# A change to a kernel

A Trainium2 kernel in Tile. Each change is traced through the code before it is run; then its result is given, and at the end why.

## The inputs

From the reference program:

~~~python
kernel_name = 'mk_gnn_resnorm_d1_gnn_r8_2c994b'
~~~

The reference program's inputs, by name, type and shape:

~~~text
x: float32 [6250, 64]
src: int32 [206250]
dst: int32 [206250]
edge_attr_64: float32 [206250, 64]
L0_gnn_u: float32 [1, 16]
L0_gnn_W1a: float32 [128, 128]
L0_gnn_b1a: float32 [128]
L0_gnn_W1b: float32 [64, 128]
L0_gnn_b1b: float32 [64]
L0_gnn_W2a: float32 [128, 128]
L0_gnn_b2a: float32 [128]
L0_gnn_W2b: float32 [64, 128]
L0_gnn_b2b: float32 [64]
L0_gnn_Wr: float32 [64, 128]
L0_gnn_br: float32 [64]
~~~

## The kernel

This version passes the check below. Parts that the changes do not touch are left out, as marked.

~~~python
from contextlib import ExitStack
import concourse.bass as bass
import concourse.tile as tile
from concourse import mybir
from concourse._compat import with_exitstack
from concourse.masks import make_identity
F32 = mybir.dt.float32
BF16 = mybir.dt.bfloat16
I32 = mybir.dt.int32
U16 = mybir.dt.uint16
AF = mybir.ActivationFunctionType
ALU = mybir.AluOpType
PSUM = bass.MemoryType.PSUM
DRAM = bass.MemoryType.DRAM
P = 128
EPS = 1e-5
GRP = 52
SUB = 4
RUNS = 4
RED = 8
# ... lines 21 to 39 left out
):
    nc = tc.nc
    N, D = x.shape
    H = w1aT.shape[1]
    E = src.shape[0]
    NT = E // P
    NB = N // P + 1
    assert E % P == 0 and N % P != 0 and 2 * D == P and H == P
    NS = -(-(NT + NB) // (RUNS * RED)) * RUNS * RED
    RUN = NS // RUNS
    NPAD = NS - NT
    W = D + 2
    const = ctx.enter_context(tc.tile_pool(name="const", bufs=1))
    dram = ctx.enter_context(tc.tile_pool(name="dram", bufs=1, space=DRAM))
    rows = dram.tile([P * NS, W], F32, name="rows")
# ... lines 55 to 69 left out
    before = const.tile([P, P], F32, name="before")
    nc.vector.tensor_scalar(before, diff_i, 0.0, None, op0=ALU.is_gt)
# ... lines 72 to 134 left out
        nc.vector.scalar_tensor_tensor(idx, a, float(NS), b, op0=ALU.mult, op1=ALU.add)
    with tc.tile_pool(name="sort", bufs=1) as sp, tc.tile_pool(name="sort_ps", bufs=1, space=PSUM) as spp:
# ... lines 137 to 149 left out
        ps = spp.tile([P, 2, NB], F32, name="cnt_ps")
# ... lines 151 to 168 left out
        part_f = sp.tile([P, 1], F32, name="part_f")
        nc.vector.tensor_copy(part_f, part_i)
        nc.vector.tensor_scalar(lastidx, last, part_f, None, op0=ALU.add)
        pads = sp.tile([P, NB], F32, name="pads")
        nc.vector.scalar_tensor_tensor(pads, tiles, float(P), total, op0=ALU.mult, op1=ALU.subtract)
# ... lines 174 to 201 left out
    with (
        tc.tile_pool(name="slot", bufs=2) as slp,
        tc.tile_pool(name="slot1", bufs=1) as slp1,
        tc.tile_pool(name="orow", bufs=2) as op,
        tc.tile_pool(name="ew", bufs=3) as ew,
        tc.tile_pool(name="eps", bufs=2, space=PSUM) as eps_p,
    ):
# ... lines 209 to 211 left out
        def slots(c0, c1):
            n = c1 - c0
            was, now = running[state["i"]], running[1 - state["i"]]
            state["i"] = 1 - state["i"]
            slot = slp1.tile([P, n], F32, name="slot", padded_shape=[P, CH * GRP])
            for b in range(NB):
                mask = slp.tile([P, n], U16, name="mask", padded_shape=[P, CH * GRP])
                nc.vector.tensor_scalar(mask, hi[:, c0:c1], float(b), None, op0=ALU.is_equal)
                scan = slp.tile([P, n], F32, name="scan", padded_shape=[P, CH * GRP])
                nc.vector.tensor_tensor_scan(
                    scan, one16[:, :n], mask, was[:, b : b + 1], op0=ALU.mult, op1=ALU.add
                )
                if b == 0:
                    nc.vector.tensor_copy(slot, scan)
                else:
                    nc.vector.copy_predicated(slot, mask, scan)
                if c1 < NT:
                    nc.scalar.copy(now[:, b : b + 1], scan[:, n - 1 : n])
            slot_i = slp1.tile([P, n], I32, name="slot_i", padded_shape=[P, CH * GRP])
            nc.vector.tensor_copy(slot_i, slot)
            to_rows(rowidx[:, c0:c1], slot_i, n, slp1)
        def scatter(idx, data):
            s = nc.gpsimd.indirect_dma_start(
                out=rows,
                out_offset=bass.IndirectOffsetOnAxis(ap=idx, axis=0),
                in_=data,
                in_offset=None,
            )
            tc.declare_no_dep(s.ins, group="slots", reason="each slot is written once")
            tc.add_to_no_dep_group("slots", s.ins)
# ... lines 242 to 292 left out
    with (
        tc.tile_pool(name="rd", bufs=3) as rp,
        tc.tile_pool(name="rd_ps", bufs=6, space=PSUM) as rpp,
    ):
        was = None
        for t0 in range(0, RUN, RED):
            rt = rp.tile([P, RUNS, RED, W], F32, name="rt")
            nc.sync.dma_start(rt, rows_v[:, :, t0 : t0 + RED, :])
            oh = rp.tile([P, RUNS, RED, P], F32, name="oh")
# ... lines 302 to 308 left out
            for j in range(RED):
                ps = rpp.tile([P, RUNS, D + 1], F32, name="sum_ps")
# ... lines 311 to 314 left out
                else:
                    for r in range(RUNS):
                        t = r * RUN + t0 + j
                        nc.vector.scalar_tensor_tensor(
                            acc[:, r, j, :], was[:, r, :], keep[:, t : t + 1], ps[:, r, :],
                            op0=ALU.mult, op1=ALU.add,
# ... lines 321 to 324 left out
    with (
        tc.tile_pool(name="node1", bufs=1) as n1,
        tc.tile_pool(name="nw", bufs=3) as nw,
        tc.tile_pool(name="nw_ps", bufs=2, space=PSUM) as nps,
    ):
# ... lines 330 to 336 left out
        for r in range(RUNS - 1):
            part = n1.tile([P, NB, D + 1], F32, name="part")
            nc.vector.tensor_tensor(
# ... lines 340 to 342 left out
                op=ALU.mult,
# ... lines 344 to 350 left out
        for b0 in range(0, NB, SUB):
# ... lines 352 to 355 left out
            nc.vector.tensor_tensor(
                zin[:, bs, D:], agg[:, bs, :D], rc[:, bs, None].to_broadcast([P, n, D]), op=ALU.mult
# ... lines 358 to 377 left out
            st = nw.tile([P, SUB, 6], F32, name="st")
# ... lines 379 to 384 left out
        for b in range(NB):
            nc.vector.tensor_scalar(
                y[:, b, :], y[:, b, :], mv[:, b, 0:1], rstd[:, b : b + 1], op0=ALU.subtract, op1=ALU.mult
# ... lines 388 to 390 left out
NG = 13
# ... lines 392 to 402 left out
SUMS, TILES = 3, 12
SEG = 9
# ... lines 405 to 410 left out
LEAD = 2
JOIN, QUAD, QROWS = 3, 4, 3
JOIN_FROM, JOIN_TO = 5, 104
# ... lines 414 to 440 left out
):
    nc = tc.nc
    D, N = xT.shape
    H = w1aT.shape[1]
    NT = srcT.shape[1]
    E = NT * P
    NB = N // P + 1
    NGR = NT // NG
    REM = N - (NB - 1) * P
    NE = len(EPOCHS)
    W = H + 2
    BLK = NG
    HALF = -(-NB // 2)
    T = BLK + 1
    DIR = BLK - JOIN
    TJ = T + 1
    order = order_of(NGR)
    assert NT % NG == 0 and NGR == sum(EPOCHS) and HEAD % BLK == 0 and sorted(order) == list(range(NGR))
    class Epoch:
        pass
    class Step:
        def __init__(self, epoch, at, lo, hi):
            self.epoch, self.at, self.lo, self.hi = epoch, at, lo, hi
    def joined(k):
        return JOIN_FROM <= k < JOIN_TO
    def by_bin(of_bin, of_rest):
        return [of_bin] * (NB - 1) + [of_rest]
    def edges_of(b, n, first=0):
        tiles = sum(DIR if joined(k) else BLK for k in range(first, first + n))
# ... lines 470 to 475 left out
    def quads_of(b, n):
        nodes = min(N, (b + 1) * P) - b * P
        mean = JOIN * P * nodes * (1 / N - 1 / E)
        n = sum(joined(k) for k in range(n))
        return nodes, n * (mean + (QUAD - 1) / 2) / QUAD, SPREAD * (n * (mean + (QUAD * QUAD - 1) / 12)) ** 0.5 / QUAD
    def quads_low(b, n):
        _, mean, dev = quads_of(b, n)
        return max(0, int(mean - dev)) * QUAD // P
    def own_of(b, nodes, k, lo, hi_):
        g = order[k]
        return max(
            0, min((g + hi_ / BLK) * N / NGR, b * P + nodes) - max((g + lo / BLK) * N / NGR, b * P)
        )
    epochs, at_blk = [], 0
    for e, n in enumerate(EPOCHS):
# ... lines 491 to 495 left out
        def top_of(b):
            nodes, mean, dev = edges_of(b, n, ep_.first)
            own = sum(own_of(b, nodes, k, JOIN if joined(k) else 0, BLK) for k in blks)
            rest = E % N if b == NB - 1 and NGR - 1 in taken else 0
# ... lines 500 to 503 left out
        for t in FULL if e == 0 else ():
            at = next(k for k in range(n) if low_of(0, k) >= t)
            hi_ = by_bin(t, low_of(NB - 1, at))
            ep_.steps.append(Step(ep_, at, lo, hi_))
# ... lines 508 to 512 left out
    qep = Epoch()
    qep.first, qep.end = JOIN_FROM, JOIN_TO
    assert JOIN_TO == EPOCHS[0]
    def quads_top(b):
        nodes, mean, dev = quads_of(b, qep.end)
        own = sum(own_of(b, nodes, k, 0, JOIN) for k in range(qep.first, qep.end))
        return -(-int(mean + (own + 2 * SPREAD) / QUAD + dev + 1) * QUAD // P)
    qep.cap = by_bin(max(quads_top(b) for b in range(NB - 1)), quads_top(NB - 1))
    qep.low = by_bin(quads_low(0, qep.end), quads_low(NB - 1, qep.end))
    qep.steps, lo = [], by_bin(0, 0)
    for t in FULLQ:
        at = next(k for k in range(qep.end + 1) if quads_low(0, k) >= t)
        hi_ = by_bin(t, quads_low(NB - 1, at))
        qep.steps.append(Step(qep, at, lo, hi_))
        lo = hi_
    assert all(a <= b for a, b in zip(lo, qep.low))
    qep.steps.append(Step(qep, qep.end, lo, qep.cap))
    QSTRIDE = max(qep.cap) * P // QUAD
    NQ = NB * QSTRIDE
    for ep_ in epochs:
        ep_.name, ep_.masked, ep_.stride = "", True, None
    qep.name, qep.masked = "q", False
    PADT = max(c - l for ep_ in epochs[:BUFS] for c, l in zip(ep_.cap, ep_.low))
    PADT = max(PADT, max(c - l for c, l in zip(qep.cap, qep.low)))
    STRIDE = max(epochs[0].cap) * P
    for e, ep_ in enumerate(epochs[BUFS:]):
        assert all(a >= b for a, b in zip(epochs[e % BUFS].cap, ep_.cap))
    const = ctx.enter_context(tc.tile_pool(name="fconst", bufs=1))
    dram = ctx.enter_context(tc.tile_pool(name="fdram", bufs=1, space=DRAM))
    buffers = [dram.tile([NB * STRIDE, W], F32, name=f"rows{i}") for i in range(BUFS)]
    for e, ep_ in enumerate(epochs):
        ep_.rows = buffers[e % BUFS]
    qep.rows = dram.tile([(NQ + P) * QUAD, W], F32, name="quads")
    relt = dram.tile([NGR, NG * P], BF16, name="relt")
    ytab = dram.tile([NB * P, H], F32, name="ytab")
    by_edge = ctx.enter_context(ExitStack())
    ep = by_edge.enter_context(tc.tile_pool(name="fedge", bufs=1))
    base_i = const.tile([1, NGR], I32, name="base_i")
    nc.sync.dma_start(base_i, first.rearrange("(o g) -> o g", o=1))
    rt_all = ep.tile([P, READS, RD * W], F32, name="rt")
    rts = [rt_all[:, i, :].rearrange("p (t f) -> p t f", f=W) for i in range(READS)]
    def lent(i, n):
        return rt_all.rearrange("p i f -> p (i f)")[:, i : i + n]
    src_i = lent(0, NT).bitcast(I32)
# ... lines 557 to 578 left out
    nc.gpsimd.iota(iota_i, pattern=[[1, P]], base=0, channel_multiplier=0)
    diff_i = const.tile([P, P], I32, name="diff_i")
    nc.gpsimd.iota(diff_i, pattern=[[1, P]], base=0, channel_multiplier=-1)
    eye_b = const.tile([P, P], F32, name="eye_b")
    nc.vector.tensor_scalar(eye_b, diff_i, 0.0, BIG, op0=ALU.is_equal, op1=ALU.mult)
# ... lines 584 to 586 left out
    nc.gpsimd.iota(part_i, pattern=[[0, 1]], base=0, channel_multiplier=1)
    part_f = const.tile([P, 1], F32, name="part_f")
    nc.vector.tensor_copy(part_f, part_i)
    nc.gpsimd.memset(near[: D + 1], 1.0)
    for e, ep_ in enumerate(epochs):
        ep_.tot = const.tile([P, 2 * HALF], F32, name=f"tot{e}")
    win_i = const.tile([1, NGR], I32, name="win_i")
    nc.vector.tensor_scalar(win_i, base_i, float(N - WIN), None, op0=ALU.min)
# ... lines 595 to 597 left out
    def bins(c0, c1):
# ... lines 599 to 605 left out
    padrow = const.tile([P, PADT * W], F32, name="padrow")
# ... lines 607 to 609 left out
    shared = const.tile([P, QROWS * QUAD * W + JOIN * QUAD * P], F32, name="shared")
    part = const.tile([P, NB, H + 1], F32, name="part")
    with (
        tc.tile_pool(name="orow", bufs=1) as op,
        tc.tile_pool(name="oh", bufs=3) as ohp,
        tc.tile_pool(name="node", bufs=4) as nodep,
        tc.tile_pool(name="cps", bufs=1, space=PSUM) as cpp,
        tc.tile_pool(name="slotp", bufs=1, space=PSUM) as slpp,
        tc.tile_pool(name="sps", bufs=2, space=PSUM) as spp,
        tc.tile_pool(name="hps", bufs=3, space=PSUM) as hp,
    ):
        by_slot = ctx.enter_context(ExitStack())
        rp = by_slot.enter_context(tc.tile_pool(name="rhs", bufs=1))
        slp = by_slot.enter_context(tc.tile_pool(name="slot", bufs=2))
        slp1 = by_slot.enter_context(tc.tile_pool(name="slot1", bufs=1))
        slm = by_slot.enter_context(tc.tile_pool(name="joinp", bufs=3))
        orows = [op.tile([P, BLK, W + 1], F32, name=f"orow{i}") for i in range(ROWS)]
        mrows = [
            shared[:, i * QUAD * W : (i + 1) * QUAD * W].rearrange("p (r f) -> p r f", f=W) for i in range(QROWS)
        ]
        join_oh = shared[:, QROWS * QUAD * W :][:, : JOIN * QUAD * P].rearrange("p (t q) -> p t q", t=JOIN)
# ... lines 631 to 635 left out
        dst_i = lent(2 * NT, NG * P)[:NGR].bitcast(I32)
        rel = lent(2 * NT + NG * P, NG * P // 2)[:NGR].bitcast(BF16)
        out_of = const.tile([P, 2], F32, name="out_of")
        nc.vector.memset(out_of, 0.0)
        at_i = const.tile([NGR, 1], I32, name="at_i")
        at_f = const.tile([NGR, 1], F32, name="at_f")
        def load_x():
            half = NB // 2 * P
# ... lines 644 to 646 left out
            nc.sync.dma_start(zT[:D, :half], xT[:, :half])
            nc.sync.dma_start(zT[:D, half:N], xT[:, half:])
# ... lines 649 to 651 left out
        def places_in_windows():
            nc.vector.tensor_scalar(at_f, at_i, float(N - WIN), None, op0=ALU.min)
            nc.vector.tensor_scalar(rel, dst_i, at_f, None, op0=ALU.subtract)
            nc.sync.dma_start(relt, rel)
        yv = ytab.rearrange("(b p) h -> p b h", p=P)
        def y_rows(b_lo, b_hi):
            for b0 in range(b_lo, b_hi, SUB):
                n = min(SUB, b_hi - b0)
                ps = hp.tile([P, SUB, H], F32, name="h_ps")
                for j in range(n):
                    b = b0 + j
                    nc.tensor.matmul(
                        ps[:, j, :], zT[: D + 1, b * P : (b + 1) * P], w1x_t, start=True, stop=True
                    )
                nc.scalar.copy(part[:, b0 : b0 + n, :H], ps[:, :n, :])
# ... lines 667 to 669 left out
        steady = cpp.tile([P, 512], F32, name="ramp")
        ramp = steady[:, :P]
        nc.vector.tensor_copy(ramp, iota_i)
        in_win = steady[:, P : P + 1]
        nc.vector.tensor_scalar(in_win, part_f, float(-D), None, op0=ALU.add)
        words = steady[:, P + 2 : P + 2 + HALF * TJ]
        on = words.bitcast(BF16)
        def starts_at(joint):
# ... lines 678 to 684 left out
            else:
                v = words[:, : HALF * T]
# ... lines 687 to 692 left out
        nc.vector.scalar_tensor_tensor(
            before_w, diff_i, 0.0, eye_b, op0=ALU.is_gt, op1=ALU.add
        )
        state = {"rt": 0, "bad": 3}
        bins(0, HEAD)
        cnt = slpp.tile([P, 2, 512], F32, name="cnt_ps")
        near_f = cnt[:, 1, 448 : 448 + NEAR]
        z_ps = steady[:, P + 2 + HALF * TJ :][:, :JOIN]
        assert DIR % 2 == 0 and DIR + JOIN == BLK == 13
        nc.vector.tensor_scalar(
            near_f[D:, :], near_i[D:, :], float(N - WIN), in_win[D:, :], op0=ALU.min, op1=ALU.add
        )
        none_b = const.tile([P, 2 * HALF], BF16, name="none_b")
        nc.vector.memset(none_b, 0.0)
        NBAD = 14 + 5 * NE + 2 * len(FULL) + 2 * len(FULLQ)
        bad = const.tile([P, NBAD], F32, name="bad")
        nc.vector.memset(bad, 0.0)
        early = const.tile([P, 2 * HALF], F32, name="early")
        quad_ramp = const.tile([P, QUAD, P], F32, name="quad_ramp")
        cumq = const.tile([P, 2 * HALF], F32, name="cumq")
        bases = [const.tile([P, 2 * HALF + 2], F32, name=f"bases{i}") for i in range(2)]
        most_q = const.tile([P, 1], F32, name="most_q")
        qplace = const.tile([P, 1], F32, name="qplace")
        qidx = const.tile([P, JOIN_TO], I32, name="qidx")
        def join_consts():
            for g in range(QUAD):
                nc.vector.tensor_scalar(
                    quad_ramp[:, g, :], ramp, float(QUAD), BIG + g, op0=ALU.mult, op1=ALU.add
                )
            nc.vector.tensor_scalar(
                cumq, ramp[:, : 2 * HALF], float(QSTRIDE), float(-NQ), op0=ALU.mult, op1=ALU.add
            )
            for t in bases:
                nc.vector.memset(t, 0.0)
            nc.vector.memset(most_q, 0.0)
            nc.vector.tensor_scalar(qplace, part_f, float(NQ), None, op0=ALU.add)
        def quads_now(t):
            nc.vector.scalar_tensor_tensor(
                t, ramp[:, : 2 * HALF], float(-QSTRIDE), cumq, op0=ALU.mult, op1=ALU.add
            )
            nc.vector.tensor_scalar(t, t, float(NQ), float(QUAD), op0=ALU.add, op1=ALU.mult)
        places = {}
        def place(lo, hi_):
            if (lo, hi_) not in places:
                places[lo, hi_] = const.tile([P, hi_ - lo], F32, name=f"place{lo}_{hi_}")
                for t0, n in tiles_of(lo, hi_):
                    at = slp.tile([P, 1], F32, name="at")
                    nc.vector.tensor_scalar(at, part_f, float(n), float(t0 * P), op0=ALU.mult, op1=ALU.add)
                    nc.vector.tensor_scalar(
                        places[lo, hi_][:, t0 - lo : t0 - lo + n], ramp[:, :n], at, None, op0=ALU.add
                    )
# ... lines 744 to 756 left out
        def wrong(tot, tiles, sign, pool):
            for b0, b1 in ((0, NB - 1), (NB - 1, NB)):
                if tiles[b0] > 0:
                    over = pool.tile([P, NB], F32, name="over")
                    nc.vector.tensor_scalar(
                        over[:, b0:b1], tot[:, b0:b1], float(tiles[b0] * P), None, op0=sign, op1=ALU.add,
                        accum_out=bad[:, state["bad"] :][:, :1],
# ... lines 764 to 772 left out
        def bins_of(k):
            ep_ = epoch_of[k]
            c0 = k * BLK
            if joined(k):
                return bins_joined(k, ep_, c0)
            if k == JOIN_TO:
                starts_at(False)
            oh = slp.tile([P, 2 * HALF * T], BF16, name="bins", padded_shape=[P, 2 * HALF * TJ])
            had = slp.tile([P, 2 * HALF * T], BF16, name="had", padded_shape=[P, 2 * HALF * TJ])
            by_bin = oh.rearrange("p (b t) -> p b t", t=T)
            was = none_b if k == ep_.first else state["had"][:, :, BLK]
            nc.vector.tensor_tensor(by_bin[:, :, 0], was, on[:, : 2 * HALF * T].rearrange("p (b t) -> p b t", t=T)[:, :, 1], op=ALU.mult)
            nc.vector.tensor_tensor(
                by_bin[:, :, 1:],
                ramp[:, : 2 * HALF, None].to_broadcast([P, 2 * HALF, BLK]),
                hi[:, None, c0 : c0 + BLK].to_broadcast([P, 2 * HALF, BLK]),
                op=ALU.is_equal,
            )
            nc.vector.tensor_tensor_scan(had, on[:, : 2 * HALF * T], oh, 0.0, op0=ALU.mult, op1=ALU.add)
            oh, had = (v.rearrange("p (b t) -> p b t", t=T) for v in (oh, had))
            state["had"] = hads[k] = had
            return oh, had
        def bins_joined(k, ep_, c0):
            oh = slp.tile([P, 2 * HALF * TJ], BF16, name="bins")
            had = slp.tile([P, 2 * HALF * TJ], BF16, name="had")
            by_bin = oh.rearrange("p (b t) -> p b t", t=TJ)
# ... lines 799 to 801 left out
            if joined(k - 1):
                nc.vector.tensor_tensor(
                    by_bin[:, :, 0 : DIR + 2 : DIR + 1], state["had"][:, :, DIR : DIR + 2],
                    one[:, :, None].to_broadcast([P, 2 * HALF, 2]), op=ALU.mult,
                )
            else:
                nc.vector.tensor_tensor(by_bin[:, :, 0], state["had"][:, :, BLK], one, op=ALU.mult)
                nc.vector.memset(by_bin[:, :, DIR + 1], 0.0)
            for t0, c, n in ((1, c0 + JOIN, DIR), (DIR + 2, c0, JOIN)):
                nc.vector.tensor_tensor(
                    by_bin[:, :, t0 : t0 + n],
                    ramp[:, : 2 * HALF, None].to_broadcast([P, 2 * HALF, n]),
                    hi[:, None, c : c + n].to_broadcast([P, 2 * HALF, n]),
                    op=ALU.is_equal,
                )
            nc.vector.tensor_tensor_scan(had, on, oh, 0.0, op0=ALU.mult, op1=ALU.add)
            oh, had = (v.rearrange("p (b t) -> p b t", t=TJ) for v in (oh, had))
            state["had"] = hads[k] = had
            return oh, had
        def counts_of(oh, had):
            t = oh.shape[2]
            ps = cnt
            for i in range(2):
                v = ps[:, i, : HALF * t].rearrange("p (b t) -> p b t", t=t)
                b = slice(i * HALF, (i + 1) * HALF)
                nc.tensor.matmul(v, one_w, had[:, b, :], start=True, stop=False)
                nc.tensor.matmul(v[:, :, : t - 1], before_w, oh[:, b, 1:], start=False, stop=True)
            return ps
        def slots(k, ps):
            ep_ = epoch_of[k]
            c0 = k * BLK
            at = (k - ep_.first) % SEG * BLK
            if at == 0:
                m = min(ep_.end - k, SEG) * BLK
                state["bin"] = slp1.tile([P, SEG * BLK], F32, name="bin_at")[:, :m]
                nc.vector.tensor_scalar(
                    state["bin"], hi[:, c0 : c0 + m], float(STRIDE), -BIG, op0=ALU.mult, op1=ALU.add
                )
            t, j0 = (TJ, JOIN) if joined(k) else (T, 0)
            n = BLK - j0
            v = ps[:, :, : HALF * t].rearrange("p i (b t) -> p i b t", t=t)
            row = slp.tile([P, T], F32, name="row")[:, :n]
            nc.vector.tensor_reduce(
                row, v[:, :, :, :n].rearrange("p i b t -> p t i b"), axis=mybir.AxisListType.XY, op=ALU.max
            )
            def by_now(t):
                nc.vector.tensor_copy(t.rearrange("p (i b) -> p i b", i=2), v[:, :, :, n])
            nc.vector.scalar_tensor_tensor(
                rowidx[:, k % RING * BLK + j0 : (k % RING + 1) * BLK], row, BIG + STRIDE - 1,
                state["bin"][:, at + j0 : at + BLK], op0=ALU.min, op1=ALU.add,
            )
            if joined(k):
                quads(k, v)
            if k + 1 == EARLY:
                by_now(early)
                wrong(early, epochs[0].low, ALU.is_gt, slp)
            for st in ep_.steps[:-1]:
                if k + 1 == st.at:
                    full = slp1.tile([P, 2 * HALF], F32, name="full")
                    by_now(full)
                    wrong(full, st.hi, ALU.is_lt, slp)
            if k + 1 == ep_.end:
                by_now(ep_.tot)
                unused(ep_)
                if (ep_.end - ep_.first) * BLK > 255:
                    most = slp.tile([P, 2 * HALF], F32, name="most")
                    nc.vector.tensor_scalar(
                        most, hads[k][:, :, n], 255.5, None, op0=ALU.is_gt, op1=ALU.add,
                        accum_out=bad[:, state["bad"] :][:, :1],
                    )
                    state["bad"] += 1
        offs, qtot = {}, const.tile([P, 2 * HALF], F32, name="qtot")
        def quads(k, v):
            base = bases[k % 2]
            of_bin = v[:, :, :, TJ - 1]
            n_i = slp1.tile([P, 2 * HALF], I32, name="n_i")
            nc.vector.tensor_scalar(
                n_i.rearrange("p (i b) -> p i b", i=2), of_bin, float(QUAD - 1), None, op0=ALU.add
            )
            nc.vector.tensor_scalar(n_i, n_i, 512 - QUAD, None, op0=ALU.bitwise_and)
            nc.vector.tensor_tensor_scan(
                base[:, 1 : 2 * HALF + 1], ones[:, : 2 * HALF], n_i, 0.0, op0=ALU.mult, op1=ALU.add
            )
            at = slp1.tile([P, 2, HALF, JOIN], F32, name="at_q")
            nc.vector.tensor_tensor(
                at, v[:, :, :, DIR + 1 : DIR + 1 + JOIN],
                base[:, : 2 * HALF].rearrange("p (i b) -> p i b", i=2)[:, :, :, None].to_broadcast([P, 2, HALF, JOIN]),
                op=ALU.add,
            )
            nc.vector.tensor_reduce(z_ps, at.rearrange("p i b t -> p t i b"), axis=mybir.AxisListType.XY, op=ALU.max)
            off = offs[k] = slm.tile([P, 2 * HALF], F32, name="off_q")
            nc.vector.scalar_tensor_tensor(
                off, base[:, : 2 * HALF], -1.0 / QUAD, cumq, op0=ALU.mult, op1=ALU.add
            )
            nc.vector.scalar_tensor_tensor(cumq, n_i, 1.0 / QUAD, cumq, op0=ALU.mult, op1=ALU.add)
            nc.vector.tensor_max(most_q, most_q, base[:, 2 * HALF : 2 * HALF + 1])
            if k + 1 == EARLY:
                now = slp1.tile([P, 2 * HALF], F32, name="full")
                quads_now(now)
                wrong(now, qep.low, ALU.is_gt, slp)
            for st in qep.steps[:-1]:
                if k + 1 == st.at:
                    now = slp1.tile([P, 2 * HALF], F32, name="full")
                    quads_now(now)
                    wrong(now, st.hi, ALU.is_lt, slp)
            if k + 1 == qep.end:
                quads_now(qtot)
                over = slp.tile([P, 1], F32, name="over_q")
                nc.vector.tensor_scalar(
                    over, most_q, float(QUAD * P), None, op0=ALU.is_gt, op1=ALU.add,
                    accum_out=bad[:, state["bad"] :][:, :1],
# ... lines 913 to 915 left out
        def join_marks(k):
            m = joins[k] = join_oh
            nc.vector.tensor_tensor(
                m, quad_ramp.rearrange("p g q -> p (g q)")[:, None, :].to_broadcast([P, JOIN, QUAD * P]),
                z_ps[:, :, None].to_broadcast([P, JOIN, QUAD * P]), op=ALU.is_equal,
            )
        def join(k):
            orow, mrow, m = orows[k % ROWS], mrows[k % QROWS], joins.pop(k)
            of = slm.tile([P, 1], F32, name="of_q")
            for g0 in range(0, QUAD, 2):
                ps = hp.tile([P, 2, W + 1], F32, name="h_ps")
                for i in range(2):
                    w = W + 1 if g0 + i == 0 else W
                    for t in range(JOIN):
                        nc.tensor.matmul(
                            ps[:, i, :w], m[:, t, (g0 + i) * P : (g0 + i + 1) * P], orow[:, t, :w],
                            start=t == 0, stop=t == JOIN - 1,
                        )
# ... lines 934 to 943 stand in the diff
            )
        def group(g):
            rhs = rhss[g % EDGES]
            if g < NEAR:
                all_of = dst[g * NG * P : (g + 1) * NG * P].rearrange("(o e) -> o e", o=1)
                s = nc.sync.dma_start(rhs[D:, :].bitcast(I32), all_of.to_broadcast([WIN, NG * P]))
                edges(g)
                with tc.issue_after(s.ins):
                    w = nc.sync.value_load(win_i[0:1, g : g + 1], min_val=0, max_val=N - WIN)
                nc.sync.dma_start(near[:D, g, :], xT[:, bass.ds(w, WIN)])
                return rhs, None, mv[g % MV]
            edges(g)
            half = NG * P // 2
            rel = rhs[D:, :].bitcast(BF16).rearrange("p (h e) -> p h e", h=2)[:, :, half:]
            s = nc.sync.dma_start(
                rel, relt[g : g + 1, :].rearrange("o (h e) -> o h e", h=2).to_broadcast([WIN, 2, half])
# ... lines 960 to 965 left out
        def columns(g):
            rhs, rel, _ = made[g]
            if g < NEAR:
                nc.vector.tensor_tensor(
                    rhs[D:, :], rhs[D:, :].bitcast(I32), near_f[D:, g : g + 1].to_broadcast([WIN, NG * P]),
                    op=ALU.is_equal,
                )
                return
            nc.vector.tensor_tensor(
                rhs[D:, :].rearrange("p (h e) -> p h e", h=2), rel,
                in_win[D:, :, None].to_broadcast([WIN, 2, NG * P // 2]), op=ALU.is_equal,
            )
        def window(g):
            ps = hp.tile([P, H], F32, name="h_ps")
            nc.tensor.matmul(ps[D:, :], near[: D + 1, g, :], w1x_t, start=True, stop=True)
            nc.scalar.copy(mv[g % MV][D:, :], ps[D:, :])
        made = {}
        done = {}
        def hidden(k, parts):
            orow = orows[k % ROWS]
            rhs, _, m = made[k]
            for k0, n in parts:
                ps = hp.tile([P, SUB, H], F32, name="h_ps")
                for j in range(n):
                    c = k0 + j
                    done[k, c] = nc.tensor.matmul(
                        ps[:, j, :], rhs[:, c * P : (c + 1) * P], m, start=True, stop=True
                    ).ins.name
                nc.scalar.activation(orow[:, k0 : k0 + n, :H], ps[:, :n, :], AF.Relu)
        def scatter(k):
            ep_ = epoch_of[k]
            e, orow = epochs.index(ep_), orows[k % ROWS]
            j0 = JOIN if joined(k) else 0
            if joined(k):
                s = nc.gpsimd.indirect_dma_start(
                    out=qep.rows.rearrange("(q r) f -> q (r f)", r=QUAD),
                    out_offset=bass.IndirectOffsetOnAxis(ap=qidx[:, k : k + 1], axis=0),
# ... lines 1003 to 1009 left out
                if k < EARLY:
                    tc.declare_no_dep(s.ins, group="qcleared", reason="no edge has these slots yet")
                if k == EARLY:
                    for c in qcleared:
                        tc.add_manual_dep(
                            s.ins, c.name,
                            mybir.DependencyInfo(mybir.DependencyClass.Sync, mybir.DependencyReason.DATA),
                            reason="edges may have these slots",
                        )
                for i, st in enumerate(qep.steps[:-1]):
                    if st.at <= k:
                        tc.declare_no_dep(s.ins, group=f"qreads{i}", reason="later edges have later slots")
            pace = {j0: 9, 7: BLK - 1}
            for j in range(j0, BLK):
                t = k * BLK + j
                s = nc.gpsimd.indirect_dma_start(
                    out=ep_.rows,
# ... lines 1027 to 1029 left out
                    in_=orow[:, j, :W],
                    in_offset=None,
                )
                tc.declare_no_dep(s.ins, group=f"slots{e}", reason="each slot is written once")
                tc.add_to_no_dep_group(f"slots{e}", s.ins)
                tc.add_to_no_dep_group(f"block{k}", s.ins)
                scattered[t] = s.ins.name
                later = (min(k + LEAD, NGR - 1), pace.get(j))
                if later in done:
                    tc.add_manual_dep(
                        s.ins, done[later],
                        mybir.DependencyInfo(mybir.DependencyClass.Sync, mybir.DependencyReason.DATA),
                        reason="first-layer rows are kept ahead of the scatters",
                    )
                for i, st in enumerate(ep_.steps[:-1]):
                    if st.at <= k:
                        tc.declare_no_dep(s.ins, group=f"reads{i}", reason="later edges have later slots")
                if k < EARLY:
                    tc.declare_no_dep(s.ins, group="cleared", reason="no edge has these slots yet")
                if k == EARLY and j == 0:
                    for c in cleared:
                        tc.add_manual_dep(
                            s.ins, c.name,
                            mybir.DependencyInfo(mybir.DependencyClass.Sync, mybir.DependencyReason.DATA),
                            reason="edges may have these slots",
                        )
        cleared, qcleared, scattered = [], [], {}
        def rows_of(ep_):
            rows = ep_.rows[: NQ * QUAD] if ep_ is qep else ep_.rows
            return rows.rearrange("(b s) f -> b s f", b=NB)
        def clear(e, i):
            ep_ = qep if e < 0 else epochs[e]
# ... lines 1062 to 1064 left out
            for b0, b1 in parts:
                c, l = ep_.cap[b0], ep_.low[b0]
                if c == l:
                    continue
                s = nc.scalar.dma_start(
                    v[b0:b1, l * P : c * P, :].rearrange("b (p r) f -> p b (r f)", p=P),
                    padrow[:, None, : (c - l) * W].to_broadcast([P, b1 - b0, (c - l) * W]),
                )
                if e <= 0:
                    tc.declare_no_dep(s.ins, group="qslots" if e else "slots0", reason="no edge has these slots yet")
                    tc.add_to_no_dep_group("qcleared" if e else "cleared", s.ins)
                    (qcleared if e else cleared).append(s.ins)
        def read(k, st, b0, nb, t0, n):
# ... lines 1078 to 1083 left out
            if st is not st.epoch.steps[-1]:
                for j in range(st.at, k + 1):
                    tc.declare_no_dep(s.ins, group=f"{st.epoch.name}block{j}", reason="later edges have later slots")
                tc.add_to_no_dep_group(f"{st.epoch.name}reads{st.epoch.steps.index(st)}", s.ins)
            blks = range(max(st.at - 1 - LEAD, st.epoch.first), st.at)
            of = [t for b in blks for t in ([*range(b * BLK, (b + 1) * BLK)] if st.epoch.masked else [("q", b)])]
            for t in of:
                if t not in scattered:
                    continue
                tc.add_manual_dep(
                    s.ins, scattered[t],
                    mybir.DependencyInfo(mybir.DependencyClass.Sync, mybir.DependencyReason.DATA),
                    reason="edges that may have these slots",
                )
            return rt
        def nodes_of(st, reads):
            ep_ = st.epoch
            res, at_tile = ohp.tile([P, TILES, P], F32, name="oh"), 0
            for b0, nb, t0, n, rt in reads:
                node = rt[:, :, H + 1]
                if ep_.masked and st is ep_.steps[-1] and t0 + n > ep_.low[b0]:
                    rest = int(b0 == NB - 1)
                    at = (0 if rest else b0 * (st.hi[b0] - st.lo[b0])) + t0 - st.lo[b0]
                    node = nodep.tile([P, RD], F32, name="node")[:, : nb * n]
                    nc.vector.scalar_tensor_tensor(
                        node, ep_.unused[rest][:, at : at + nb * n], FAR, rt[:, :, H + 1], op0=ALU.mult, op1=ALU.add
                    )
                nc.vector.tensor_tensor(
                    res[:, at_tile : at_tile + nb * n, :],
                    ramp[:, None, :].to_broadcast([P, nb * n, P]),
                    node[:, :, None].to_broadcast([P, nb * n, P]),
                    op=ALU.is_equal,
# ... lines 1116 to 1126 stand in the diff
                            start=t0 + t == st.lo[b], stop=t0 + t == st.hi[b] - 1,
                        )
                        at_tile += 1
        def reads_of(st):
            res, b = [], 0
            while b < NB:
                lo, hi_ = st.lo[b], st.hi[b]
# ... lines 1134 to 1150 left out
        class Sums:
            def __init__(self, k, st, reads):
                self.st, self.reads = st, [(*r, read(k, st, *r)) for r in reads]
                self.b0 = reads[0][0]
                self.nb = reads[-1][0] + reads[-1][1] - self.b0
        issued, marked, totals = [], [], []
        def mark():
            if issued:
                g = issued.pop(0)
                g.oh = nodes_of(g.st, g.reads)
                marked.append(g)
        def collect(n):
            while len(totals) > n:
                g = totals.pop(0)
                to = part[:, g.b0 : g.b0 + g.nb, :]
                if g.st is steps[0]:
# ... lines 1167 to 1182 stand in the diff
            for st, after in zip(sts, sts[1:]):
                grs = groups_of(st)
                n = after.at - st.at
                for i in range(n):
                    groups_at[st.at + LATE + i] += [(st, g) for g in grs[i * len(grs) // n : (i + 1) * len(grs) // n]]
        to_issue = []
        def issue(k):
            while to_issue and sum(len(g.reads) for g in issued + marked) + len(to_issue[0][1]) <= READS:
                issued.append(Sums(k, *to_issue.pop(0)))
# ... lines 1192 to 1198 left out
        def nodes_ahead(b0):
# ... lines 1200 to 1207 left out
            nc.vector.tensor_scalar(nq[:, cols], qp[:, : n * P], -1.0, None, op0=ALU.mult)
# ... lines 1209 to 1221 left out
        for g in range(3):
            made[g] = group(g)
        window(0)
        counts = counts_of(*bins_of(0))
        columns(0)
        slots(0, counts)
        for k, ep_ in enumerate(epoch_of):
            if k + 3 < NGR:
                made[k + 3] = group(k + 3)
            due = len(issued) + len(marked) + len(to_issue)
            to_issue += groups_at[k]
            nc.scalar.copy(orows[k % ROWS][:, :, H + 1], lo[:, k * BLK : (k + 1) * BLK])
            if joined(k):
# ... lines 1235 to 1240 left out
            if k == 0:
                hidden(k, ((0, 4), (4, 3), (7, 3), (10, 3)))
# ... lines 1243 to 1245 left out
            if k + 1 < NGR:
                counts = counts_of(*ahead)
            if k > 0:
                hidden(k, ((0, 4), (4, 3), (7, 3)))
            if k + 2 < NEAR:
                window(k + 2)
            if k == NEAR - 6:
                load_x()
                load_dst()
# ... lines 1255 to 1260 stand in the diff
                bins(HEAD, NT)
                for i, o in enumerate((ALU.min, ALU.max)):
                    nc.vector.tensor_reduce(out_of[:NGR, i : i + 1], rel, axis=mybir.AxisListType.X, op=o)
            if k == 1:
                wn1b, wn2b = load(w1b, "wn1b"), load(w2b, "wn2b")
                b1b_c, b2b_c = column(b1b, "b1b_c"), column(b2b, "b2b_c")
                w2x_t = const.tile([D + 1, H], F32, name="w2x_t")
# ... lines 1268 to 1274 left out
            if k == 4:
# ... lines 1276 to 1284 left out
                nc.vector.tensor_scalar(nwzz_t, wps, -1.0, None, op0=ALU.mult)
                wps = hp.tile([P, H + D], F32, name="h_ps")
                nc.tensor.matmul(wps[D : D + 1, :H], b1b_c, w2m_t, start=True, stop=True)
                nc.tensor.matmul(wps[D : D + 1, H:], b2b_c, wrz_t, start=True, stop=True)
                nc.vector.tensor_add(w2x_t[D:, :], w2x_t[D:, :], wps[D : D + 1, :H])
                nc.vector.tensor_add(wrx_t[D:, :], wrx_t[D:, :], wps[D : D + 1, H:])
                nc.vector.tensor_add(wrx_t[:D, :], wrx_t[:D, :], ident[:D, :D])
            if 0 <= k - PRE < -(-NB // SUB):
                nodes_ahead((k - PRE) * SUB)
# ... lines 1294 to 1313 stand in the diff
                y_rows(0, Y_AHEAD)
            if k == NEAR - 4:
                y_rows(Y_AHEAD, NB)
                places_in_windows()
        for k in range(NGR - LEAD, NGR):
            scatter(k)
        for k in range(NGR, NGR + LATE):
            to_issue += groups_at[k]
            issue(k)
            while issued or marked:
                sum_next()
                issue(k)
# ... lines 1326 to 1328 left out
        with tc.tile_pool(name="nw", bufs=3) as nw:
            class Nodes:
                def __init__(self, g):
                    self.b0, self.nb = g.b0, g.nb
                    self.bins = slice(g.b0, g.b0 + g.nb)
                    self.cols = slice(g.b0 * P, (g.b0 + g.nb) * P)
                def means(self):
                    rc = nw.tile([P, SUMS], F32, name="rc")[:, : self.nb]
                    nc.vector.tensor_scalar(rc, part[:, self.bins, H], 1.0, None, op0=ALU.max)
# ... lines 1338 to 1353 left out
                def residual(self):
# ... lines 1355 to 1359 left out
                    nc.vector.tensor_add(y[:, : self.nb, :], p3[:, : self.nb, :], xr[:, self.bins, :])
                    st = nw.tile([P, SUMS, 6], F32, name="st")
# ... lines 1362 to 1366 left out
                def written(self):
# ... lines 1368 to 1371 left out
                    off = nw.tile([P, SUMS], F32, name="off")
                    nc.vector.scalar_tensor_tensor(
                        off[:, :n], mvr[:, :n, 0], -1.0, rstd[:, :n], op0=ALU.mult, op1=ALU.mult
                    )
                    for j in range(n):
                        nc.scalar.activation(
                            y[:, j, :], y[:, j, :], AF.Identity, bias=off[:, j : j + 1], scale=rstd[:, j : j + 1]
# ... lines 1379 to 1388 left out
            for i in range(n_last + 5):
                issue(NGR)
                if i < n_last:
                    on_way.append(Nodes(sum_next()))
                else:
                    collect(0)
                issue(NGR)
# ... lines 1396 to 1400 left out
            nc.vector.tensor_scalar(bad[:, 1:2], out_of[:, 1:2], float(WIN - 1), None, op0=ALU.is_gt)
# ... lines 1402 to 1404 left out
            wrong(qtot, qep.cap, ALU.is_gt, nw)
            wrong(qtot, qep.low, ALU.is_lt, nw)
            past = nw.tile([P, 1], F32, name="past")
            nc.vector.tensor_scalar(past, part_f, float(REM), None, op0=ALU.is_ge)
# ... lines 1409 to 1412 left out
            nc.vector.tensor_scalar(
                none, cnt_all, 0.5, None, op0=ALU.is_lt, op1=ALU.add, accum_out=bad[:, 2:3]
# ... lines 1415 to 1419 left out
            nc.vector.tensor_reduce(sum_bad, bad_ps, axis=mybir.AxisListType.X, op=ALU.add)
# ... lines 1421 to 1423 left out
def kernel(**inputs):
# ... lines 1425 to 1433 left out
    of = (np.asarray(order_of(src.size // (P * NG)))[:, None] * (P * NG) + np.arange(P * NG)).reshape(-1)
    src_o, dst_o, edge_o = src[of], dst[of], edge[of]
# ... lines 1436 to 1459 left out
    with tile.TileContext(nc) as tc:
        with tc.tile_pool(name="flag", bufs=1) as fp:
# ... lines 1462 to 1469 left out
~~~

## The check

Each version is built for the chip and then run in the instruction-level simulator with its race detector on. The run must end, and the outputs must be finite and agree with the reference within bounds. A version can fail by a data race, a semaphore race, a deadlock, NaN or inf, wrong values, a read of memory that it has not written, or a refusal by the build. The simulator fills memory that was never written with NaN and refuses most reads of bytes that still belong to an earlier tile. Tile gives a tile its slot at its first write; tiles of one tag take their slots in the order in which the code first writes them, while other ready work may be reordered; a deadlock over slots is found when the kernel is built. The race detector takes semaphore waits and drains, with what follows from them, as order. Queue order serves between TensorE's matmuls and transposes, except in the row-tile case below; on another engine it does not order a compute instruction's write after an earlier compute instruction's read, whatever the distance. It also counts as data races, when nothing orders them, two engines on one PSUM bank and 32-partition quadrant, reads included; two matmuls from different row tiles of one tiling mode into one bank and quadrant; and two Pool instructions in which different Q7 cores both read or both write the same 16 partitions, the cores being counted from each operand's start partition. A wait on an engine's compute instruction covers its earlier compute instructions. Most reads of SBUF or PSUM bytes last written under another tensor's name are refused, padding included.

## Change 1, to the kernel above

~~~diff
--- before.py
+++ after.py
@@ -934,10 +934,13 @@
                 nc.scalar.copy(mrow[:, g0 : g0 + 2, :], ps[:, :, :W])
                 if g0 == 0:
                     nc.scalar.copy(of, ps[:, 0, W:])
+            ofs[k] = of
+        ofs = {}
+        def join_places(k):
             s = slm.tile([P, 1], F32, name="s_q")
             hit = slp1.tile([P, 2 * HALF], F32, name="hit_q")
             nc.vector.scalar_tensor_tensor(
-                hit, ramp[:, 1 : 2 * HALF + 1], of, offs.pop(k), op0=ALU.is_equal, op1=ALU.mult, accum_out=s
+                hit, ramp[:, 1 : 2 * HALF + 1], ofs.pop(k), offs.pop(k), op0=ALU.is_equal, op1=ALU.mult, accum_out=s
             )
             nc.vector.tensor_scalar(
                 qidx[:, k : k + 1], s, qplace, float(NQ + P - 1), op0=ALU.add, op1=ALU.min
@@ -1116,11 +1119,14 @@
                 )
                 at_tile += nb * n
             return res
-        def summed(st, reads, oh, of_bin):
+        def summed(st, reads, oh, of_bin, bins=None):
             at_tile = 0
             for b0, nb, t0, n, rt in reads:
                 for j in range(nb):
                     b = b0 + j
+                    if bins and b not in bins:
+                        at_tile += n
+                        continue
                     for t in range(n):
                         nc.tensor.matmul(
                             of_bin(b), oh[:, at_tile, :], rt[:, j * n + t, : H + 1],
@@ -1167,16 +1173,25 @@
                     nc.scalar.copy(to, g.ps[:, : g.nb, :])
                 else:
                     nc.vector.tensor_add(to, to, g.ps[:, : g.nb, :])
-        def sum_next():
+        def sum_first():
             if not marked:
                 mark()
             g = marked.pop(0)
             g.ps = spp.tile([P, SUMS, H + 1], F32, name="sum_ps")
-            summed(g.st, g.reads, g.oh, lambda b: g.ps[:, b - g.b0, :])
+            g.half = range(g.b0, g.b0 + -(-g.nb // 2))
+            summed(g.st, g.reads, g.oh, lambda b: g.ps[:, b - g.b0, :], g.half)
+            return g
+        def sum_rest(g):
+            if g.nb > len(g.half):
+                summed(
+                    g.st, g.reads, g.oh, lambda b: g.ps[:, b - g.b0, :], range(g.half.stop, g.b0 + g.nb)
+                )
             totals.append(g)
             mark()
             collect(1)
             return g
+        def sum_next():
+            return sum_rest(sum_first())
         epoch_of = [ep_ for ep_ in epochs for _ in range(ep_.end - ep_.first)]
         groups_at = [[] for _ in range(NGR + LATE)]
         for sts in (steps, [*qep.steps, epochs[1].steps[-1]]):
@@ -1255,6 +1270,8 @@
             if k + 2 < NGR:
                 columns(k + 2)
                 ahead = bins_of(k + 2)
+            if joined(k - 1):
+                join_places(k - 1)
             if k == NEAR - 5:
                 nc.sync.dma_start(src_i[:, HEAD:], srcT[:, HEAD:])
             if k == NEAR - 2:
@@ -1294,20 +1311,22 @@
             if k in clears:
                 clear(*clears[k])
             issue(k)
-            for i in range(max(due, 1)):
-                if due > 0:
-                    sum_next()
-                    issue(k)
-                if i == 0 and k + 1 < NGR:
-                    slots(k + 1, counts)
-                if i == min(1, max(due, 1) - 1):
-                    if k > 0:
-                        hidden(k, ((10, 3),))
-                    if joined(k):
-                        join(k)
-                    made.pop(k)
-                    if k >= LEAD:
-                        scatter(k - LEAD)
+            g = sum_first() if due > 0 else None
+            if k + 1 < NGR:
+                slots(k + 1, counts)
+            if k > 0:
+                hidden(k, ((10, 3),))
+            if joined(k):
+                join(k)
+            made.pop(k)
+            if g:
+                sum_rest(g)
+                issue(k)
+            if k >= LEAD:
+                scatter(k - LEAD)
+            for i in range(1, due):
+                sum_next()
+                issue(k)
             if due == 0:
                 collect(0)
             if k == NEAR - 5:
~~~

### Trace

1. The diff, hunk by hunk.
 - Hunk 1 ends `join(k)` at `ofs[k] = of`. The index arithmetic moves into `join_places(k)`: tags `s_q` (slm, 3 bufs) and `hit_q` (slp1), with `qidx` column k.
 - Hunk 2 gives `summed` a `bins` filter that advances `at_tile` past skipped bins.
 - Hunk 3 splits `sum_next` into `sum_first` (first half of the bins of one `sum_ps` bank) and `sum_rest`.
 - Hunk 4 calls `join_places(k - 1)` in iteration k, after `ahead = bins_of(k + 2)`.
 - Hunk 5 unrolls the sum loop: `sum_first`, `slots(k+1)`, `hidden`, `join`, `sum_rest`, `issue`, `scatter(k-LEAD)`, then the remaining `sum_next` calls.

2. Hunk 1, lifetime of `of`. Is the tile overwritten before its delayed read?
 - `nc.scalar.copy(of, ps[:, 0, W:])` writes it in iteration k, and `join_places(k)` reads it in iteration k+1, before that iteration's `join(k+1)`.
 - First trip: of(5) is written at k=5 and read at k=6; of(6) is written later in k=6. At most two generations are live.
 - `slm = ... tc.tile_pool(name="joinp", bufs=3)` has three slots, so generation 8 waits on of(5), whose only reader is already in the code.

3. Lifetime of `off_q`, which now lives one iteration longer.
 - `quads(k)` runs inside `slots(k)`, in iteration k-1. So off(5) is written in iteration 4, off(6) in 5 and off(7) in 6.
 - `offs.pop(5)` now occurs in iteration 6, before `slots(7, counts)` of that iteration.
 - Two tiles are live at the pop, and the third slot is free for off(7). No slot has to be taken from a tile whose reader comes later in the code, so no cycle arises.

4. Do `ofs` and `offs` have every key, and is `qidx` written before its scatter?
 - Iterations 5 to 103 fill `ofs`. `if joined(k - 1)` is true for k = 6 to 104, which pops 5 to 103. At k=0, `joined(-1)` is false.
 - `scatter(5)` runs in iteration 7, `qidx[:, 5:6]` having been written in iteration 6. A middle trip, 50: written at 51, scattered at 52. Last: 103 is written at 104 and scattered at 105.
 - `if k >= LEAD: scatter(k - LEAD)` with `LEAD = 2` closes it with one iteration to spare.
 - `ofs = {}` is assigned in the builder body before the main loop, so the closure finds it.

5. Operands of the moved instruction. `hit` takes `ramp` from PSUM, `of` as a [P, 1] SBUF scalar and `off` from SBUF.
 - The Trainium skill's PSUM page allows VectorE at most one tensor input from PSUM; `ramp` is the only one.
 - `s` comes from `accum_out` and is read by the next VectorE instruction. Queue order would not protect that read, but both are tracked tile accesses and Tile emits the wait.
 - `ramp` lies in the `steady` bank, which the code shown works only with VectorE; no second engine is added there by the move.

6. Hunk 2, `at_tile` by hand. Take a group of three bins, b0=6, with one read (6, 3, t0, 2, rt).
 - `g.half = range(6, 6 + 2)`. First call: bin 6 uses tiles 0-1, bin 7 uses 2-3, bin 8 is skipped with `at_tile += n` to 6.
 - Second call, `range(8, 9)`: bins 6 and 7 add 2 each, and bin 8 uses tiles 4-5. These match the unsplit columns of `oh`.
 - With separate reads per bin (nb=1) the same additions apply, and `rt[:, j * n + t, ...]` does not depend on the filter.
 - Could an empty range be falsy and sum everything twice? `-(-nb // 2)` is at least 1, and `if g.nb > len(g.half)` guards the second call. For nb=1 the second call is skipped.

7. PSUM accumulation across the split. `sum_ps` is 3 × 129 × 4 = 1548 bytes, one bank.
 - By the Trainium skill's PSUM page, a `start` matmul clears the written-bits of the whole bank, not its data. A bin left open while another bin's `start` comes would therefore lose its sum.
 - The split is by whole bins: every tile of bin 6 and bin 7 is issued in `sum_first`, and bin 8's `start` comes later. Closed bins keep their data.
 - The bin-by-bin order of the reads comes from `reads_of` and `groups_of`, partly left out. The filter keeps their relative order within a bin, and can only separate bins further.
 - Matmuls between the halves go to `h_ps` tiles from pool `hps`, a different bank from any live `sum_ps`.

8. Slots of `sum_ps` (2 bufs).
 - On entry to `sum_first`, `totals` holds at most one, since `collect(1)` ended the last sum. The new tile is the second.
 - Between the halves neither `slots`, `hidden` nor `join` allocates that tag. `sum_rest` appends and collects the older one.
 - No reader of `g.ps` appears before `totals.append(g)`, so no half sum is added to `part`.

9. Buffers `oh` and `rt`. `g` leaves `marked` in `sum_first`, so `issue` would no longer count its reads against READS. Is `issue` called in the gap?
 - The gap contains only `slots`, `hidden`, `join` and `made.pop`. `issue(k)` follows `sum_rest(g)`, whose matmuls on `rt` are by then in the code, so a new read into that slot is ordered after them.
 - `mark()` likewise runs after the second half; the tag `oh` holds no more tiles than before.

10. Hunk 5, counts and order.
 - due=0: `g` is None, `slots`, `hidden`, `join` and `scatter` still run, `range(1, 0)` is empty and `collect(0)` follows.
 - due=1: one sum. due=3: one split sum and two more. The totals agree with the old loop.
 - `if g:` tests a `Sums` object, which defines neither `__len__` nor `__bool__`, hence true.
 - `scatter(k-2)` looks up `(k, 9)` and `(k, 12)` in `done`; `hidden(k, ((10, 3),))` precedes it, and for k=0 everything is made earlier.
 - `join(k)` needs tiles 0-2 of `orow`, written by `hidden` earlier in the iteration, and `join_oh`, whose `join_marks` call is in left-out lines that the diff does not alter.

11. Does a read lose its order against a scatter?
 - For due ≥ 2 some `issue(k)` calls now come after `scatter(k-2)` rather than before it. An extra scatter can only add keys to `scattered`, so no manual dependency is lost.
 - A non-final read exempts blocks `range(st.at, k + 1)`, which hold only slots beyond `st.hi`; earlier blocks keep their named deps, with tracked order from other groups.
 - Final-step reads exempt nothing in `read`'s printed lines, and follow ordinary tracking on the row buffer.

12. Engine neighbours and waits.
 - TensorE now runs half a sum, `hidden`, `join`, then the other half; each input was produced earlier in the code, so no backward dependency exists.
 - VectorE gets `join_places(k-1)` ahead of `slots(k+1)`, waiting on a ScalarE copy from the previous iteration. That copy depends on `join(k-1)` matmuls, which depend on nothing in iteration k.
 - No SBUF tile is added, and no DMA or semaphore by hand is touched.

13. Weighing. No fault was met. The riskiest new access is the delayed read of `off_q` and `of_q` in `join_places`, closed by `bufs=3` together with the call standing before `slots(k + 1, counts)`. Next is the split bank, closed by halves made of whole bins. What remains is left-out scheduling detail. The forecast is a pass.

Verdict before the run: it passes the check (chance of passing: 88 in 100).

### Result

The version failed with a data race.

~~~text
RaceCondition: Single-core race (core 0)
WRITE(quads_67) without proper synchronization with prior op WRITE(quads_67) that updates DMASW4_49 to 1072, but this WRITE only waited on DMASW4_49 >= 1056. Both are SDMA packets (numbered per (queue, engine) ring, over the whole run, in the order their producers registered them): prior is packet #532 on SWDGE queue 0 (qPoolDynamic) engine 12; current is packet #538 on SWDGE queue 0 (qPoolDynamic) engine 12: same ring (engine 12), but no packet from #532 up to (not including) #538 carries DMB or WB, and a bit on the later packet itself orders nothing before it. Remedy: DMB or WB on the earlie [cut]
Prior Instruction I-6512 :  PL DMACopy wait:S[DVE_49]>=962 out=[dt.float32@quads_67_set:[[520, 14240], [1, 520]]] in=[dt.float32@shared_117_set+520:[[3096, 128], [1, 520]], dt.int32@qidx_196_set+46:[[104, 128], [1, 1]], R[Pool_last_index_6510]] queue=qPoolDynamic mode=Copy oob_is_err=True cce_op=AluOpType.bypass single_packet=False ant_dge_precooked=False  update:S[DMASW4_49]+=16
Current Instruction I-6650 :  PL DMACopy wait:S[DVE_49]>=984 out=[dt.float32@quads_67_set:[[520, 14240], [1, 520]]] in=[dt.float32@shared_117_set+1040:[[3096, 128], [1, 520]], dt.int32@qidx_196_set+47:[[104, 128], [1, 1]], R[Pool_last_index_6648]] queue=qPoolDynamic mode=Copy oob_is_err=True cce_op=AluOpType.bypass single_packet=False ant_dge_precooked=False  update:S[DMASW2_49]+=16
~~~

## Trying a fix

The message sets the quad scatter of block 47 (`qidx` +47) against that of block 46 (`qidx` +46): DMASW4_49 should have reached 1072, and only 1056 was awaited. The text is cut at its remedy. A row without a hit leaves `s` at 0, so its index is `qplace`, NQ + p: partition p of every block writes the same spare row. `mrows` orders only blocks three apart. The packets are six apart, so likely the ten other scatters per block no longer all lie between two quad scatters and no reused semaphore orders them. Likely `join_places(k - 1)`, which delays `qidx`, set this off. A repair must order each quad scatter after the previous one's completion. An explicit edge in `scatter` does so however the queue is filled, and leaves the moved work alone.

~~~diff
--- before.py
+++ after.py
@@ -1011,4 +1011,11 @@
                 tc.add_to_no_dep_group(f"qblock{k}", s.ins)
                 scattered["q", k] = s.ins.name
+                if "quads" in state:
+                    tc.add_manual_dep(
+                        s.ins, state["quads"],
+                        mybir.DependencyInfo(mybir.DependencyClass.Sync, mybir.DependencyReason.DATA),
+                        reason="unused quads of all blocks share their rows",
+                    )
+                state["quads"] = s.ins.name
                 if k < EARLY:
                     tc.declare_no_dep(s.ins, group="qcleared", reason="no edge has these slots yet")
~~~

Each quad scatter waits for the full completion of the previous one, so the chain covers every pair on the spare rows. All edges point back in the code, hence no cycle, and no tile is added. The risk is that a no-dependency group set in the left-out lines also suppresses the manual edge, or that the new schedule shows another pair whose order came only from reused semaphores. The existing manual edges speak for the form. Chance of passing: 77 in 100.

The patched version failed with a data race.

~~~text
RaceCondition: Single-core race (core 0)
WRITE(quads_67) without proper synchronization with prior op WRITE(quads_67) that updates DMASW4_49 to 1072, but this WRITE only waited on DMASW4_49 >= 1056. Both are SDMA packets (numbered per (queue, engine) ring, over the whole run, in the order their producers registered them): prior is packet #532 on SWDGE queue 0 (qPoolDynamic) engine 12; current is packet #538 on SWDGE queue 0 (qPoolDynamic) engine 12: same ring (engine 12), but no packet from #532 up to (not including) #538 carries DMB or WB, and a bit on the later packet itself orders nothing before it. Remedy: DMB or WB on the earlie [cut]
[cut]
~~~

### A second try, on top of the first

The first cause stands, but its patch fell short: the same pair, packets #532 and #538, shows again with 1056 awaited against 1072. The manual edge drew no wait, likely because both scatters are in a no-dependency group of the left-out lines. The overlap between neighbouring blocks is to go instead. Each partition without a hit gets NQ + p in every block. With spare row NQ + (k % QROWS) * P + p, two blocks meet there only when QROWS apart. That pair is ordered: `join(k)` overwrites `mrows[k % QROWS]` only after the scatter of k - QROWS has completed, and the scatter of k waits for that copy. `off` must lose what `qplace` gains, so that real rows stay put. Table size and upper bound grow alike, and the ineffective edge is dropped.

~~~diff
--- before.py
+++ after.py
@@ -543,5 +543,5 @@
     for e, ep_ in enumerate(epochs):
         ep_.rows = buffers[e % BUFS]
-    qep.rows = dram.tile([(NQ + P) * QUAD, W], F32, name="quads")
+    qep.rows = dram.tile([(NQ + QROWS * P) * QUAD, W], F32, name="quads")
     relt = dram.tile([NGR, NG * P], BF16, name="relt")
     ytab = dram.tile([NB * P, H], F32, name="ytab")
@@ -713,5 +713,5 @@
         bases = [const.tile([P, 2 * HALF + 2], F32, name=f"bases{i}") for i in range(2)]
         most_q = const.tile([P, 1], F32, name="most_q")
-        qplace = const.tile([P, 1], F32, name="qplace")
+        qplace = const.tile([P, QROWS], F32, name="qplace")
         qidx = const.tile([P, JOIN_TO], I32, name="qidx")
         def join_consts():
@@ -726,5 +726,6 @@
                 nc.vector.memset(t, 0.0)
             nc.vector.memset(most_q, 0.0)
-            nc.vector.tensor_scalar(qplace, part_f, float(NQ), None, op0=ALU.add)
+            for r in range(QROWS):
+                nc.vector.tensor_scalar(qplace[:, r : r + 1], part_f, float(NQ + r * P), None, op0=ALU.add)
         def quads_now(t):
             nc.vector.scalar_tensor_tensor(
@@ -938,11 +939,14 @@
         ofs = {}
         def join_places(k):
+            r, off = k % QROWS, offs.pop(k)
+            if r:
+                nc.vector.tensor_scalar(off, off, float(-r * P), None, op0=ALU.add)
             s = slm.tile([P, 1], F32, name="s_q")
             hit = slp1.tile([P, 2 * HALF], F32, name="hit_q")
             nc.vector.scalar_tensor_tensor(
-                hit, ramp[:, 1 : 2 * HALF + 1], ofs.pop(k), offs.pop(k), op0=ALU.is_equal, op1=ALU.mult, accum_out=s
+                hit, ramp[:, 1 : 2 * HALF + 1], ofs.pop(k), off, op0=ALU.is_equal, op1=ALU.mult, accum_out=s
             )
             nc.vector.tensor_scalar(
-                qidx[:, k : k + 1], s, qplace, float(NQ + P - 1), op0=ALU.add, op1=ALU.min
+                qidx[:, k : k + 1], s, qplace[:, r : r + 1], float(NQ + (r + 1) * P - 1), op0=ALU.add, op1=ALU.min
             )
         def group(g):
@@ -1011,11 +1015,4 @@
                 tc.add_to_no_dep_group(f"qblock{k}", s.ins)
                 scattered["q", k] = s.ins.name
-                if "quads" in state:
-                    tc.add_manual_dep(
-                        s.ins, state["quads"],
-                        mybir.DependencyInfo(mybir.DependencyClass.Sync, mybir.DependencyReason.DATA),
-                        reason="unused quads of all blocks share their rows",
-                    )
-                state["quads"] = s.ins.name
                 if k < EARLY:
                     tc.declare_no_dep(s.ins, group="qcleared", reason="no edge has these slots yet")
~~~

Neighbouring quad scatters no longer name a common row, and blocks three apart are ordered through `mrows`. A hit keeps its row, since the shift cancels exactly in fp32; a miss stays inside the enlarged table, which `rows_of` cuts at NQ * QUAD as before. `qplace` grows to 12 bytes per partition. The risks are a left-out bound on the old table size, and another pair whose order rested on reused semaphores. Both look smaller than the cured fault. Chance of passing: 77 in 100.

The patched version passed the check.

The run confirms that the race is gone once neighbouring blocks use different spare rows; the patched version was not run on a chip. It cures the fault, keeps every part of the change, and adds no wait by hand. It costs 256 more spare quads, two more VectorE instructions at set-up and one more in two blocks of three. The first try's "Each quad scatter waits for the full completion of the previous one" was refuted. Its "A repair must order each quad scatter after the previous one's completion" was too strict: giving neighbours separate rows was enough. That a group of the left-out lines dropped its edge is a guess that no run tested.

## Why change 1 failed

Two DMA writes to one row need a completion wait between them; a place in the same queue gives none, as the Trainium skill's DMA page says. Before the change the protection was likely accidental: in code order successive quad scatters are eleven apart, beyond the 8 software-DMA semaphores, whose reuse likely brings a wait. On a chip the writes are unordered too, but `rows_of` takes `[: NQ * QUAD]`, so nothing in the printed lines reads those rows: only the checker objects.

The trace in hindsight. Step 11 is the gap: "Does a read lose its order against a scatter?" It never asked about one quad scatter against the next. Step 4 took "one iteration to spare" as enough; that orders the index before its own DMA, not one DMA before another. Step 12 saw `join_places` move but asked only about backward dependencies, not whether a later-ready `qidx` may let edge scatters be issued ahead of the quad scatter. Step 13's "No fault was met" rested on that.

The printed lines showed the collision: `qplace` is `part_f` plus `NQ` with no k in it, `qep.rows` holds only `NQ + P` quads, and the clamp is `NQ + P - 1`. They also showed the order that the patched version uses: `mrows` is reused every `QROWS` blocks, which ties a quad scatter to the one three before it and leaves its nearer neighbours without a wait. That Tile adds no wait of its own between two quad scatters rests on left-out lines, which likely put them in the group `qslots`, as the printed lines put the edge scatters in `slots{e}`. How close two quad scatters come in the queue was not computable from the page. The slot counts of steps 2 and 3, the bank size and the tile indices recount correctly.

To carry over. When a change can move DMA writes that Tile has been told not to order, check whether any two of them share bytes, dump rows included, and which waits order those two, directly or through other instructions; spacing in program order is not a wait.
